# Step schedule around the shared output PSUM bank: order of output transpose, next-pair projection, and the final residual add

A Trainium2 kernel in raw Bass, reviewed for correctness before it was run.

## The reference

~~~python
import numpy as np
import jax
import jax.numpy as jnp
def _softmax(x, axis=-1):
    return jax.nn.softmax(x, axis=axis)
def _gelu(x):
    return jax.nn.gelu(x, approximate=True)
def _silu(x):
    return jax.nn.silu(x)
def _sigmoid(x):
    return jax.nn.sigmoid(x)
def _layernorm(x, axis=-1, eps=1e-05):
    m = jnp.mean(x, axis=axis, keepdims=True)
    v = jnp.var(x, axis=axis, keepdims=True)
    return (x - m) / jnp.sqrt(v + eps)
def _scatter_add(tgt, idx, src, axis=0):
    return tgt.at[idx].add(src)
def _segment_sum(src, seg, n):
    return jax.ops.segment_sum(src, seg, n)
kernel_name = 'mk_adj_preln_d2_adj_r2_637f2f'
def setup_inputs(seed: int=0):
    np.random.seed(seed)
    _w = jnp.asarray
    def _rec_inputs():
        import jax
        import jax.numpy as jnp
        _gk = jax.random.key(seed)
        x = -0.0002928 + 1 * jax.random.normal(jax.random.fold_in(_gk, 1), (32, 256, 128), jnp.float32)
        _a = jax.random.bernoulli(jax.random.fold_in(_gk, 2), 0.03125, (32, 256, 256))
        _a = jnp.logical_or(_a, jnp.swapaxes(_a, -1, -2))
        _a = jnp.logical_or(_a, jnp.eye(256, dtype=bool))
        _af = _a.astype(jnp.float32)
        _af = _af * jax.random.uniform(jax.random.fold_in(_gk, 3), (32, 256, 256), jnp.float32, 0.05, 1)
        adj = _af
        return (x, adj)
    x, adj = _rec_inputs()
    def _L0_gnn_setup():
        import jax, jax.numpy as jnp
        import numpy as np
        key = jax.random.key(seed)
        k1, k2, k3, k4 = jax.random.split(key, 4)
        B, N, F_in, F_out = (8, 1024, 128, 128)
        inp = jax.random.normal(k1, (B, N, F_in), dtype=jnp.float32)
        adj = jax.random.uniform(k2, (B, N, N), dtype=jnp.float32)
        stdv = 1.0 / np.sqrt(F_out)
        weight = jax.random.uniform(k3, (F_in, F_out), dtype=jnp.float32, minval=-stdv, maxval=stdv)
        bias = jax.random.uniform(k4, (F_out,), dtype=jnp.float32, minval=-stdv, maxval=stdv)
        return {'input': inp, 'adj': adj, 'weight': weight, 'bias': bias}
    _L0_gnn_all = _L0_gnn_setup()
    _L0_gnn_in = {k: v for k, v in _L0_gnn_all.items() if k in ('weight', 'bias')}
    del _L0_gnn_all
    def _L1_gnn_setup():
        import jax, jax.numpy as jnp
        import numpy as np
        from jax import lax
        DIM = 128
        EPS = 1e-05
        def _bn(h, g, b, m, v):
            scale = g / jnp.sqrt(v + EPS)
            return h * scale[None, :, None] + (b - m * scale)[None, :, None]
        def _conv1d(h, w, pad):
            return lax.conv_general_dilated(h, w, window_strides=(1,), padding=[(pad, pad)], dimension_numbers=('NCH', 'OIH', 'NCH'))
        key = jax.random.key(seed)
        ks = jax.random.split(key, 16)
        bs, n, d = (16, 1024, DIM)
        s = 0.05
        return {'x': jax.random.normal(ks[0], (bs, n, d), jnp.float32), 'mask': jnp.ones((bs, n, n), jnp.float32), 'w_se': jax.random.normal(ks[1], (3, d), jnp.float32) * s, 'b_se': jnp.zeros((3,), jnp.float32), 'conv1_w': jax.random.normal(ks[2], (d, d, 1), jnp.float32) * s, 'bn1_g': jnp.ones((d,), jnp.float32), 'bn1_b': jnp.zeros((d,), jnp.float32), 'bn1_m': jnp.zeros((d,), jnp.float32), 'bn1_v': jnp.ones((d,), jnp.float32), 'conv2_w': jax.random.normal(ks[3], (d, d, 17), jnp.float32) * s, 'bn2_g': jnp.ones((d,), jnp.float32), 'bn2_b': jnp.zeros((d,), jnp.float32), 'bn2_m': jnp.zeros((d,), jnp.float32), 'bn2_v': jnp.ones((d,), jnp.float32), 'w_msg': jax.random.normal(ks[4], (d, d), jnp.float32) * s, 'b_msg': jnp.zeros((d,), jnp.float32), 'w_ih': jax.random.normal(ks[5], (3 * d, 2 * d), jnp.float32) * s, 'b_ih': jnp.zeros((3 * d,), jnp.float32), 'w_hh': jax.random.normal(ks[6], (3 * d, d), jnp.float32) * s, 'b_hh': jnp.zeros((3 * d,), jnp.float32)}
    _L1_gnn_all = _L1_gnn_setup()
    _L1_gnn_in = {k: v for k, v in _L1_gnn_all.items() if k in ('w_se', 'b_se', 'conv1_w', 'bn1_g', 'bn1_b', 'bn1_m', 'bn1_v', 'conv2_w', 'bn2_g', 'bn2_b', 'bn2_m', 'bn2_v', 'w_msg', 'b_msg', 'w_ih', 'b_ih', 'w_hh', 'b_hh')}
    del _L1_gnn_all
    return {'x': x, 'adj': adj, 'L0_gnn_weight': _L0_gnn_in['weight'], 'L0_gnn_bias': _L0_gnn_in['bias'], 'L1_gnn_w_se': _L1_gnn_in['w_se'], 'L1_gnn_b_se': _L1_gnn_in['b_se'], 'L1_gnn_conv1_w': _L1_gnn_in['conv1_w'], 'L1_gnn_bn1_g': _L1_gnn_in['bn1_g'], 'L1_gnn_bn1_b': _L1_gnn_in['bn1_b'], 'L1_gnn_bn1_m': _L1_gnn_in['bn1_m'], 'L1_gnn_bn1_v': _L1_gnn_in['bn1_v'], 'L1_gnn_conv2_w': _L1_gnn_in['conv2_w'], 'L1_gnn_bn2_g': _L1_gnn_in['bn2_g'], 'L1_gnn_bn2_b': _L1_gnn_in['bn2_b'], 'L1_gnn_bn2_m': _L1_gnn_in['bn2_m'], 'L1_gnn_bn2_v': _L1_gnn_in['bn2_v'], 'L1_gnn_w_msg': _L1_gnn_in['w_msg'], 'L1_gnn_b_msg': _L1_gnn_in['b_msg'], 'L1_gnn_w_ih': _L1_gnn_in['w_ih'], 'L1_gnn_b_ih': _L1_gnn_in['b_ih'], 'L1_gnn_w_hh': _L1_gnn_in['w_hh'], 'L1_gnn_b_hh': _L1_gnn_in['b_hh']}
def reference(x, adj, L0_gnn_weight, L0_gnn_bias, L1_gnn_w_se, L1_gnn_b_se, L1_gnn_conv1_w, L1_gnn_bn1_g, L1_gnn_bn1_b, L1_gnn_bn1_m, L1_gnn_bn1_v, L1_gnn_conv2_w, L1_gnn_bn2_g, L1_gnn_bn2_b, L1_gnn_bn2_m, L1_gnn_bn2_v, L1_gnn_w_msg, L1_gnn_b_msg, L1_gnn_w_ih, L1_gnn_b_ih, L1_gnn_w_hh, L1_gnn_b_hh):
    import jax
    import jax.numpy as jnp
    def _L0_gnn_ref(input, adj, weight, bias):
        import jax, jax.numpy as jnp
        import numpy as np
        d = adj.sum(axis=1) ** (-0.5)
        adj_norm = d[:, :, None] * adj * d[:, None, :]
        support = jnp.einsum('bnf,fo->bno', input, weight)
        output = jnp.einsum('bnm,bmo->bno', adj_norm, support) + bias
        return output
    def _L1_gnn_ref(x, mask, w_se, b_se, conv1_w, bn1_g, bn1_b, bn1_m, bn1_v, conv2_w, bn2_g, bn2_b, bn2_m, bn2_v, w_msg, b_msg, w_ih, b_ih, w_hh, b_hh):
        import jax, jax.numpy as jnp
        import numpy as np
        from jax import lax
        DIM = 128
        EPS = 1e-05
        def _bn(h, g, b, m, v):
            scale = g / jnp.sqrt(v + EPS)
            return h * scale[None, :, None] + (b - m * scale)[None, :, None]
        def _conv1d(h, w, pad):
            return lax.conv_general_dilated(h, w, window_strides=(1,), padding=[(pad, pad)], dimension_numbers=('NCH', 'OIH', 'NCH'))
        d = x.shape[-1]
        xc = jnp.transpose(x, (0, 2, 1))
        h = _bn(_conv1d(xc, conv1_w, 0), bn1_g, bn1_b, bn1_m, bn1_v)
        h = jax.nn.relu(h)
        h = _bn(_conv1d(h, conv2_w, 8), bn2_g, bn2_b, bn2_m, bn2_v)
        x_conv = jnp.transpose(jax.nn.relu(h + xc), (0, 2, 1))
        s = x @ w_se.T + b_se
        sq = jnp.sum(s * s, axis=-1)
        dist = sq[:, :, None] + sq[:, None, :] - 2.0 * jnp.einsum('bnd,bmd->bnm', s, s)
        A = jnp.exp(-dist) * mask
        msg = jax.nn.relu(x @ w_msg.T + b_msg)
        x_nmp = jnp.einsum('bnm,bmd->bnd', A, msg)
        x_in = jnp.concatenate([x_conv, x_nmp], axis=-1)
        gi = x_in @ w_ih.T + b_ih
        gh = x @ w_hh.T + b_hh
        gi_r, gi_z, gi_n = (gi[..., :d], gi[..., d:2 * d], gi[..., 2 * d:])
        gh_r, gh_z, gh_n = (gh[..., :d], gh[..., d:2 * d], gh[..., 2 * d:])
        r = jax.nn.sigmoid(gi_r + gh_r)
        z = jax.nn.sigmoid(gi_z + gh_z)
        nn_ = jnp.tanh(gi_n + r * gh_n)
        return (1.0 - z) * nn_ + z * x
    h = jnp.maximum(_layernorm(x, axis=-1), 0.0)
    x = x + _L0_gnn_ref(h, adj, L0_gnn_weight, L0_gnn_bias)
    h = jnp.maximum(_layernorm(x, axis=-1), 0.0)
    x = x + _L1_gnn_ref(h, adj, L1_gnn_w_se, L1_gnn_b_se, L1_gnn_conv1_w, L1_gnn_bn1_g, L1_gnn_bn1_b, L1_gnn_bn1_m, L1_gnn_bn1_v, L1_gnn_conv2_w, L1_gnn_bn2_g, L1_gnn_bn2_b, L1_gnn_bn2_m, L1_gnn_bn2_v, L1_gnn_w_msg, L1_gnn_b_msg, L1_gnn_w_ih, L1_gnn_b_ih, L1_gnn_w_hh, L1_gnn_b_hh)
    return x
_drawn_inputs = setup_inputs
def setup_inputs(seed=0):
    import zlib
    import numpy as np
    out = dict(_drawn_inputs(seed))
    spreads = {'L1_gnn_b_se': (0.0, 2.0),
     'L1_gnn_bn1_g': (1.0, 0.6),
     'L1_gnn_bn1_b': (0.0, 0.347),
     'L1_gnn_bn1_m': (0.0, 0.327),
     'L1_gnn_bn1_v': (1.0, 0.6),
     'L1_gnn_bn2_g': (1.0, 0.6),
     'L1_gnn_bn2_b': (0.0, 0.624),
     'L1_gnn_bn2_m': (0.0, 0.522),
     'L1_gnn_bn2_v': (1.0, 0.6),
     'L1_gnn_b_msg': (0.0, 0.1),
     'L1_gnn_b_ih': (0.0, 0.283),
     'L1_gnn_b_hh': (0.0, 0.409)}
    factors = {}
    for name, (base, spread) in spreads.items():
        noise = np.random.default_rng([zlib.crc32(name.encode()), seed]).standard_normal(out[name].shape)
        drawn = base * np.exp(spread * noise) if base else spread * noise
        out[name] = jnp.asarray(drawn.astype(out[name].dtype))
    for name, factor in factors.items():
        out[name] = (out[name] * factor).astype(out[name].dtype)
    return out
~~~

## The kernel before

This version gave wrong values:

~~~text
output 0 (32, 256, 128): relative error 9.702e-01 (under 2e-2 is asked for); farthest at (17, 2, 27): -3.56158447265625 for 3.468430519104004
~~~

~~~python
from contextlib import ExitStack
import concourse.bass as bass
from concourse import mybir
P = 128
TAPS = 17
PAD = TAPS // 2
LN_EPS = 1e-5
BN_EPS = 1e-5
F32 = mybir.dt.float32
F32R = mybir.dt.float32r
ACT = mybir.ActivationFunctionType
ALU = mybir.AluOpType
BN1_G, BN1_B, BN1_M, BN1_V, BN2_G, BN2_B, BN2_M, BN2_V, IH_R, IH_Z, IH_N, HH_R, HH_Z, HH_N = range(14)
ROW_BIAS0, ROW_BMSG = range(2)
def build_program(nc, x, adj, w0_in, w1_in, w2_in, wse_in, bse_in, wmsg_in, wih_in, whh_in, cols_in, rows_in, y):
    B, N, D = x.shape
    assert D == P and N == 2 * P and B % 2 == 0
    PAIRS = B // 2
    TILES = 2 * N // P
    NT = N // P
    COLS = 2 * N
    KQ = 3 * 32
    W0 = 0
    W1 = W0 + P
    WS = W1 + P
    WM = WS + KQ
    WHH = WM + P
    WIH = WHH + 3 * P
    W2 = WIH + 6 * P
    WEND = W2 + TAPS * P
    with ExitStack() as ctx:
        def sb(name, shape, dt=F32):
            return ctx.enter_context(nc.sbuf_tensor(name, shape, dt))
        def sem(name):
            return ctx.enter_context(nc.semaphore(name))
        bank = [ctx.enter_context(nc.psum_tensor(f"bank{b}", [P, COLS], F32)) for b in range(8)]
        ps_c1, ps_s, ps_msg, ps_u, ps_conv, ps_out = bank[4], bank[5], bank[6], bank[1], bank[0], bank[7]
        ps_kernel, ps_yT, ps_hT, ps_adjT = bank[2:4], bank[7], bank[1], bank[2:4]
        ps_nmp, ps_ghn, ps_r, ps_z, ps_gin = bank[5], bank[7], bank[4], bank[6], bank[0]
        w_f = sb("w_f", [P, WEND])
        w_hi = sb("w_hi", [P, WEND], F32R)
        w_lo = sb("w_lo", [P, WEND], F32R)
        cols = sb("cols", [P, 14])
        rows = sb("rows", [P, 2, P])
        bse = sb("bse", [KQ, 1])
        bn_scale_row = sb("bn_scale_row", [P, 2, P])
        bn_scale_col = sb("bn_scale_col", [P, 2])
        bn_shift = sb("bn_shift", [P, 2])
        gate_bias = sb("gate_bias", [P, 3])
        minus_half = sb("minus_half", [P, 2, TILES])
        ones = sb("ones", [P, P])
        bn_diag = sb("bn_diag", [P, 2, P])
        ident = sb("ident", [P, P])
        X = [sb(f"X{q}", [P, TILES, P]) for q in range(2)]
        ADJ = [sb(f"ADJ{q}", [P, 2, NT, N]) for q in range(2)]
        adjT = [sb(f"adjT{q}", [P, 2, NT, N]) for q in range(2)]
        stats0 = sb("stats0", [P, TILES, 6])
        parts0 = sb("parts0", [P, TILES, 5])
        mean0 = sb("mean0", [P, TILES])
        powers0 = sb("powers0", [P, 2, TILES])
        roots0 = sb("roots0", [P, 2, TILES])
        scale0 = sb("scale0", [P, TILES])
        deg = [sb(f"deg{q}", [P, TILES]) for q in range(2)]
        xn0 = sb("xn0", [P, TILES, P])
        h0 = sb("h0", [P, TILES, P])
        uT_hi = sb("uT_hi", [P, COLS], F32R)
        uT_lo = sb("uT_lo", [P, COLS], F32R)
        xb = sb("xb", [P, TILES, P])
        X1 = [sb(f"X1_{q}", [P, TILES, P]) for q in range(2)]
        stats1 = sb("stats1", [P, TILES, 6])
        parts1 = sb("parts1", [P, TILES, 5])
        mean1 = sb("mean1", [P, TILES])
        power1 = sb("power1", [P, TILES])
        rstd1 = sb("rstd1", [P, TILES])
        xn1 = sb("xn1", [P, TILES, P])
        hT = [sb(f"hT{q}", [P, COLS]) for q in range(2)]
        hT_hi = [sb(f"hT_hi{q}", [P, COLS], F32R) for q in range(2)]
        hT_lo = [sb(f"hT_lo{q}", [P, COLS], F32R) for q in range(2)]
        c1 = sb("c1", [P, COLS])
        c1_hi = sb("c1_hi", [P, 2, N + 2 * PAD], F32R)
        c1_lo = sb("c1_lo", [P, 2, N + 2 * PAD], F32R)
        kL = sb("kL", [KQ, COLS])
        kR = sb("kR", [KQ, COLS])
        msg_b = sb("msg_b", [P, TILES, P])
        msg = sb("msg", [P, TILES, P])
        kern = sb("kern", [P, 2, NT, N])
        edges = sb("edges", [P, 2, NT, N])
        cr = sb("cr", [P, COLS])
        xc_hi = sb("xc_hi", [P, COLS], F32R)
        xc_lo = sb("xc_lo", [P, COLS], F32R)
        nmp_hi = sb("nmp_hi", [P, COLS], F32R)
        nmp_lo = sb("nmp_lo", [P, COLS], F32R)
        half_ghn = sb("half_ghn", [P, COLS])
        tanh_r = sb("tanh_r", [P, COLS])
        tanh_z = sb("tanh_z", [P, COLS])
        rg = sb("rg", [P, COLS])
        n_in = sb("n_in", [P, COLS])
        n_gate = sb("n_gate", [P, COLS])
        h_minus_n = sb("h_minus_n", [P, COLS])
        z_part = sb("z_part", [P, COLS])
        yT = sb("yT", [P, COLS])
        OUT = [sb(f"OUT{q}", [P, TILES, P]) for q in range(2)]
        weights_in = [sem(f"weights_in{c}") for c in range(3)]
        wse_zero, wse_in_place = sem("wse_zero"), sem("wse_in_place")
        pool_prep, dve_prep = sem("pool_prep"), sem("dve_prep")
        ident_ready, consts_ready = sem("ident_ready"), sem("consts_ready")
        weights_hi, weights_lo = sem("weights_hi"), sem("weights_lo")
        scaled, scaled_cols, diag_ready, bn_rows_done, vectors_ready = sem("scaled"), sem("scaled_cols"), sem("diag_ready"), sem("bn_rows_done"), sem("vectors_ready")
        x_loaded = [sem(f"x_loaded{q}") for q in range(2)]
        adj_loaded = [sem(f"adj_loaded{q}") for q in range(2)]
        y_stored = [sem(f"y_stored{q}") for q in range(2)]
        adjT_done, u_done, out_done, hT_done = sem("adjT_done"), sem("u_done"), sem("out_done"), sem("hT_done")
        c1_done, s_done, msg_done, conv_done = sem("c1_done"), sem("s_done"), sem("msg_done"), sem("conv_done")
        kernel_done, nmp_done, ghn_done = sem("kernel_done"), sem("nmp_done"), sem("ghn_done")
        r_done, z_done, gin_done, yT_done = sem("r_done"), sem("z_done"), sem("gin_done"), sem("yT_done")
        adjT_copied, h0_ready, uT_hi_ready, hT_ready = sem("adjT_copied"), sem("h0_ready"), sem("uT_hi_ready"), sem("hT_ready")
        c1_ready, k_by_act, kern_ready, xc_hi_ready = sem("c1_ready"), sem("k_by_act"), sem("kern_ready"), sem("xc_hi_ready")
        nmp_hi_ready, half_ghn_ready = sem("nmp_hi_ready"), sem("half_ghn_ready")
        tanh_r_ready, tanh_z_ready, n_ready = sem("tanh_r_ready"), sem("tanh_z_ready"), sem("n_ready")
        stats0_ready, xn0_ready = sem("stats0_ready"), sem("xn0_ready")
        uT_lo_ready, x1_ready = sem("uT_lo_ready"), sem("x1_ready")
        stats1_ready, xn1_ready = sem("stats1_ready"), sem("xn1_ready")
        hT_hi_ready, c1_hi_ready, k_by_dve, msg_b_ready = sem("hT_hi_ready"), sem("c1_hi_ready"), sem("k_by_dve"), sem("msg_b_ready")
        edges_ready = sem("edges_ready")
        cr_ready, xc_lo_ready, nmp_lo_ready = sem("cr_ready"), sem("xc_lo_ready"), sem("nmp_lo_ready")
        rg_ready, n_in_ready, z_part_ready, yT_ready, out_ready = sem("rg_ready"), sem("n_in_ready"), sem("z_part_ready"), sem("yT_ready"), sem("out_ready")
        deg_ready, roots0_ready, scale0_ready, xb_ready = sem("deg_ready"), sem("roots0_ready"), sem("scale0_ready"), sem("xb_ready")
        rstd1_ready, hT_lo_ready, c1_lo_ready = sem("rstd1_ready"), sem("hT_lo_ready"), sem("c1_lo_ready")
        msg_ready, hn_ready = sem("msg_ready"), sem("hn_ready")
        def loads_of(n, q):
            return 8 * (n - q) + 16
        x_pairs = x.rearrange("(n b) (t p) d -> n p (b t) d", b=2, p=P)
        y_pairs = y.rearrange("(n b) (t p) d -> n p (b t) d", b=2, p=P)
        adj_pairs = adj.rearrange("(n b) (t p) m -> n p b t m", b=2, p=P)
        def sweep(eng, step):
            step(0, 0)
            steady = (PAIRS - 3) // 2 * 2
            with eng.Fori(1, 1 + steady, 2) as i:
                step(i, 1)
                step(i + 1, 0)
            for n in range(1 + steady, PAIRS):
                step(n, n % 2)
        def exists(n):
            return not isinstance(n, int) or 0 <= n < PAIRS
        block = ctx.enter_context(nc.Block())
        @block.sync
        def _(sp):
            def load(n, q):
                sp.dma_start(ADJ[q][:, 0], adj_pairs[n, :, 0]).then_inc(adj_loaded[q], 16)
                sp.dma_start(ADJ[q][:, 1], adj_pairs[n, :, 1]).then_inc(adj_loaded[q], 16)
                sp.dma_start(X[q][:], x_pairs[n]).then_inc(x_loaded[q], 16)
            for q in range(2):
                sp.sem_inc(y_stored[q], 16)
            load(0, 0)
            sp.dma_start(rows[:], rows_in.unsqueeze(0).broadcast_to([P, 2, P])).then_inc(weights_in[0], 16)
            sp.dma_start(w_f[:, W0:W0 + P], w0_in).then_inc(weights_in[0], 16)
            sp.dma_start(cols[:], cols_in).then_inc(weights_in[0], 16)
            load(1, 1)
            sp.dma_start(w_f[:, W2:WEND], w2_in).then_inc(weights_in[2], 16)
            def step(i, q):
                if exists(i + 2):
                    sp.wait_ge(adjT_done, 2 * (i + 1))
                    sp.wait_ge(xn0_ready, i + 1)
                    sp.wait_ge(xb_ready, i + 1)
                    load(i + 2, q)
                if exists(i - 1):
                    sp.wait_ge(out_ready, i)
                    sp.dma_start(y_pairs[i - 1], OUT[1 - q][:]).then_inc(y_stored[1 - q], 16)
            sweep(sp, step)
            sp.wait_ge(out_ready, PAIRS)
            sp.dma_start(y_pairs[PAIRS - 1], OUT[(PAIRS - 1) % 2][:]).then_inc(y_stored[(PAIRS - 1) % 2], 16)
            for q in range(2):
                sp.wait_ge(y_stored[q], 16 * (PAIRS // 2 + 1))
        @block.tensor
        def _(pe):
            def w(part, at, width=P):
                return part[:, at:at + width]
            def product(out, left, right, first, last):
                (lh, ll), (rh, rl) = left, right
                pe.matmul(out, lh, rh, start=first, stop=False)
                pe.matmul(out, ll, rh, start=False, stop=False)
                return pe.matmul(out, lh, rl, start=False, stop=last)
            def weight(at, width=P):
                return w(w_hi, at, width), w(w_lo, at, width)
            def transpose_adj(n, q):
                pe.wait_ge(adj_loaded[q], 2 * loads_of(n, q))
                for b in range(2):
                    pe_bank = ps_adjT[b][:].rearrange("p (m n) -> p m n", m=NT)
                    for mt in range(NT):
                        for nt in range(NT):
                            last = pe.transpose(pe_bank[:, mt, nt * P:(nt + 1) * P],
                                                ADJ[q][:, b, nt, mt * P:(mt + 1) * P], ident[:])
                    last.then_inc(adjT_done, 1)
            def aggregate(n, q):
                pe.wait_ge(h0_ready, n + 1)
                pe.wait_ge(adjT_copied, 4 * (n + 1))
                for b in range(2):
                    for mt in range(NT):
                        last = pe.matmul(ps_u[:, b * N:(b + 1) * N], h0[:, b * NT + mt, :], adjT[q][:, b, mt, :],
                                         start=(mt == 0), stop=(mt == NT - 1))
                last.then_inc(u_done, 1)
            def project(n):
                pe.wait_ge(uT_lo_ready, n + 1)
                for t in range(TILES):
                    c = slice(t * P, (t + 1) * P)
                    last = product(ps_out[:, c], (uT_hi[:, c], uT_lo[:, c]), weight(W0), True, True)
                last.then_inc(out_done, 1)
            def transpose_h(n):
                pe.wait_ge(xn1_ready, n + 1)
                for t in range(TILES):
                    last = pe.transpose(ps_hT[:, t * P:(t + 1) * P], xn1[:, t, :], ident[:])
                last.then_inc(hT_done, 1)
            def transpose_y(n):
                pe.wait_ge(yT_ready, n + 1)
                for t in range(TILES):
                    last = pe.transpose(ps_yT[:, t * P:(t + 1) * P], yT[:, t * P:(t + 1) * P], ident[:])
                last.then_inc(yT_done, 1)
            def head(n, q):
                hp = (hT_hi[q][:], hT_lo[q][:])
                pe.wait_ge(hT_hi_ready, n + 1)
                pe.wait_ge(hT_lo_ready, n + 1)
                if exists(n - 1):
                    pe.wait_ge(tanh_r_ready, n)
                product(ps_c1[:], weight(W1), hp, True, True).then_inc(c1_done, 1)
                product(ps_s[0:KQ, :], weight(WS, KQ), hp, True, True).then_inc(s_done, 1)
                if exists(n - 1):
                    pe.wait_ge(tanh_z_ready, n)
                for t in range(TILES):
                    c = slice(t * P, (t + 1) * P)
                    last = product(ps_msg[:, c], (hT_hi[q][:, c], hT_lo[q][:, c]), weight(WM), True, True)
                last.then_inc(msg_done, 1)
            def conv(n, a, b):
                for k in range(a, b):
                    part, tap = divmod(k, TAPS)
                    if k == 0:
                        pe.wait_ge(c1_hi_ready, n + 1)
                        if exists(n - 1):
                            pe.wait_ge(n_in_ready, n)
                    if k == 2 * TAPS:
                        pe.wait_ge(c1_lo_ready, n + 1)
                    left = w(w_lo if part == 1 else w_hi, W2 + tap * P)
                    right = (c1_lo if part == 2 else c1_hi)[:, :, tap:tap + N]
                    last = pe.matmul(ps_conv[:].rearrange("p (b n) -> p b n", b=2), left, right,
                                     start=(k == 0), stop=(k == 3 * TAPS - 1))
                if b == 3 * TAPS:
                    last.then_inc(conv_done, 1)
            def distances(n):
                pe.wait_ge(k_by_act, 3 * (n + 1))
                pe.wait_ge(k_by_dve, n + 1)
                for b in range(2):
                    for mt in range(NT):
                        c = b * N + mt * P
                        last = pe.matmul(ps_kernel[b][:, mt * N:(mt + 1) * N], kL[:, c:c + P], kR[:, b * N:(b + 1) * N],
                                         start=True, stop=True)
                    last.then_inc(kernel_done, 1)
            def messages(n):
                pe.wait_ge(edges_ready, 2 * (n + 1))
                pe.wait_ge(msg_ready, n + 1)
                for b in range(2):
                    for mt in range(NT):
                        last = pe.matmul(ps_nmp[:, b * N:(b + 1) * N], msg[:, b * NT + mt, :], edges[:, b, mt, :],
                                         start=(mt == 0), stop=(mt == NT - 1))
                last.then_inc(nmp_done, 1)
            def gates(n, q):
                hp, cp, mp = (hT_hi[q][:], hT_lo[q][:]), (xc_hi[:], xc_lo[:]), (nmp_hi[:], nmp_lo[:])
                r, z, g = 0, P, 2 * P
                product(ps_ghn[:], weight(WHH + g), hp, True, True).then_inc(ghn_done, 1)
                product(ps_r[:], weight(WHH + r), hp, True, False)
                product(ps_z[:], weight(WHH + z), hp, True, False)
                pe.wait_ge(xc_hi_ready, n + 1)
                pe.wait_ge(xc_lo_ready, n + 1)
                product(ps_r[:], weight(WIH + r), cp, False, False)
                pe.wait_ge(nmp_hi_ready, n + 1)
                pe.wait_ge(nmp_lo_ready, n + 1)
                product(ps_r[:], weight(WIH + 3 * P + r), mp, False, True).then_inc(r_done, 1)
                product(ps_z[:], weight(WIH + z), cp, False, False)
                product(ps_z[:], weight(WIH + 3 * P + z), mp, False, True).then_inc(z_done, 1)
                product(ps_gin[:], weight(WIH + g), cp, True, False)
                product(ps_gin[:], weight(WIH + 3 * P + g), mp, False, True).then_inc(gin_done, 1)
            pe.wait_ge(ident_ready, 1)
            transpose_adj(0, 0)
            aggregate(0, 0)
            pe.wait_ge(weights_lo, 1)
            project(0)
            transpose_h(0)
            transpose_adj(1, 1)
            pe.wait_ge(diag_ready, 2)
            pe.matmul(ps_conv[:, 0:2 * P], ones[:], bn_diag[:].rearrange("p v o -> p (v o)"),
                      start=True, stop=True).then_inc(bn_rows_done, 1)
            pe.wait_ge(weights_lo, 3)
            pe.wait_ge(consts_ready, 7)
            def step(i, q):
                head(i, q)
                if exists(i + 1):
                    pe.wait_ge(hT_ready, i + 1)
                    aggregate(i + 1, 1 - q)
                conv(i, 0, 10)
                if exists(i + 1):
                    if exists(i - 1):
                        pe.wait_ge(half_ghn_ready, i)
                    project(i + 1)
                conv(i, 10, 16)
                distances(i)
                conv(i, 16, 36)
                if exists(i - 1):
                    if exists(i + 1):
                        pe.wait_ge(x1_ready, i + 2)
                    transpose_y(i - 1)
                conv(i, 36, 3 * TAPS)
                if exists(i + 1):
                    transpose_h(i + 1)
                pe.wait_ge(kern_ready, 2 * (i + 1))
                if exists(i + 2):
                    transpose_adj(i + 2, q)
                messages(i)
                if exists(i - 1):
                    pe.wait_ge(out_ready, i)
                elif exists(i + 1):
                    pe.wait_ge(x1_ready, i + 2)
                gates(i, q)
            sweep(pe, step)
            transpose_y(PAIRS - 1)
        @block.scalar
        def _(act):
            act.dma_start(w_f[:, W1:W1 + P], w1_in).then_inc(weights_in[1], 16)
            act.dma_start(w_f[:, WM:WM + P], wmsg_in).then_inc(weights_in[1], 16)
            act.dma_start(w_f[:, WHH:WIH], whh_in).then_inc(weights_in[1], 16)
            act.dma_start(w_f[:, WIH:W2].rearrange("p (c g) -> p c g", c=2), wih_in).then_inc(weights_in[1], 16)
            act.wait_ge(wse_zero, 2)
            for g in range(3):
                act.dma_start(w_f[:, WS + 32 * g:WS + 32 * g + 3], wse_in).then_inc(wse_in_place, 16)
                act.dma_start(bse[32 * g:32 * g + 3, :], bse_in).then_inc(wse_in_place, 16)
            def copy_adj(n, q):
                for b in range(2):
                    act.wait_ge(adjT_done, 2 * n + b + 1)
                    if b == 0:
                        act.wait_ge(roots0_ready, n)
                    for mt in range(NT):
                        t = b * NT + mt
                        act.activation(adjT[q][:, b, mt, :], ps_adjT[b][:, mt * N:(mt + 1) * N], ACT.Copy,
                                       accum_out=powers0[:, 1, t:t + 1]).then_inc(adjT_copied, 1)
            def relu_h0(n):
                act.wait_ge(xn0_ready, n + 1)
                act.activation(h0[:], xn0[:], ACT.Relu).then_inc(h0_ready, 1)
            def copy_u(n):
                act.wait_ge(u_done, n + 1)
                act.activation(uT_hi[:], ps_u[:], ACT.Copy).then_inc(uT_hi_ready, 1)
            def relu_h(n, q):
                act.wait_ge(hT_done, n + 1)
                act.activation(hT[q][:], ps_hT[:], ACT.Relu).then_inc(hT_ready, 1)
            copy_adj(0, 0)
            relu_h0(0)
            copy_u(0)
            relu_h(0, 0)
            copy_adj(1, 1)
            relu_h0(1)
            act.wait_ge(wse_in_place, 96)
            act.wait_ge(vectors_ready, 4)
            act.wait_ge(consts_ready, 7)
            def step(i, q):
                act.wait_ge(c1_done, i + 1)
                act.activation(c1[:], ps_c1[:], ACT.Relu, bias=bn_shift[:, 0:1]).then_inc(c1_ready, 1)
                act.wait_ge(s_done, i + 1)
                act.activation(kL[0:32, :], ps_s[0:32, :], ACT.Identity, bias=bse[0:32, :]).then_inc(k_by_act, 1)
                act.activation(kL[32:64, :], ps_s[32:64, :], ACT.Square, bias=bse[32:64, :]).then_inc(k_by_act, 1)
                act.activation(kR[64:96, :], ps_s[64:96, :], ACT.Square, bias=bse[64:96, :]).then_inc(k_by_act, 1)
                if exists(i + 1):
                    copy_u(i + 1)
                for b in range(2):
                    act.wait_ge(kernel_done, 2 * i + b + 1)
                    act.activation(kern[:, b], ps_kernel[b][:].rearrange("p (m n) -> p m n", m=NT),
                                   ACT.Exp).then_inc(kern_ready, 1)
                if exists(i + 1):
                    relu_h(i + 1, 1 - q)
                act.wait_ge(cr_ready, i + 1)
                act.activation(xc_hi[:], cr[:], ACT.Relu).then_inc(xc_hi_ready, 1)
                if exists(i + 2):
                    copy_adj(i + 2, q)
                act.wait_ge(nmp_done, i + 1)
                act.activation(nmp_hi[:], ps_nmp[:], ACT.Copy).then_inc(nmp_hi_ready, 1)
                act.wait_ge(ghn_done, i + 1)
                act.activation(half_ghn[:], ps_ghn[:], ACT.Identity, bias=gate_bias[:, 2:3],
                               scale=0.5).then_inc(half_ghn_ready, 1)
                if exists(i + 2):
                    relu_h0(i + 2)
                act.wait_ge(r_done, i + 1)
                act.activation(tanh_r[:], ps_r[:], ACT.Tanh, bias=gate_bias[:, 0:1],
                               scale=0.5).then_inc(tanh_r_ready, 1)
                act.wait_ge(z_done, i + 1)
                act.activation(tanh_z[:], ps_z[:], ACT.Tanh, bias=gate_bias[:, 1:2],
                               scale=0.5).then_inc(tanh_z_ready, 1)
                act.wait_ge(n_in_ready, i + 1)
                act.activation(n_gate[:], n_in[:], ACT.Tanh, bias=cols[:, IH_N:IH_N + 1]).then_inc(n_ready, 1)
            sweep(act, step)
        @block.vector
        def _(dve):
            def norm_stats(n, source, stats, parts, mean, power, stats_sem):
                for t in range(TILES):
                    dve.bn_stats(stats[:, t, :], source[:, t, :]).then_inc(stats_sem, 1)
                even, odd = stats[:, :, 0:3], stats[:, :, 3:6]
                dve.wait_ge(stats_sem, 10 * n + 4)
                dve.tensor_tensor(parts[:, :, 0:2], even[:, :, 1:3], odd[:, :, 1:3], ALU.add).then_inc(stats_sem, 1)
                dve.tensor_tensor(parts[:, :, 2], even[:, :, 1], odd[:, :, 1], ALU.subtract).then_inc(stats_sem, 1)
                dve.wait_ge(stats_sem, 10 * n + 6)
                dve.tensor_scalar(mean[:], parts[:, :, 0], 0.5, None, ALU.mult).then_inc(stats_sem, 1)
                dve.scalar_tensor_tensor(out=parts[:, :, 3], in0=parts[:, :, 2], scalar=0.25, in1=parts[:, :, 2],
                                         op0=ALU.mult, op1=ALU.mult).then_inc(stats_sem, 1)
                dve.tensor_scalar(parts[:, :, 4], parts[:, :, 1], 1.0 / P, LN_EPS,
                                  ALU.mult, ALU.add).then_inc(stats_sem, 1)
                dve.wait_ge(stats_sem, 10 * n + 9)
                dve.tensor_tensor(power, parts[:, :, 3], parts[:, :, 4], ALU.add).then_inc(stats_sem, 1)
            def stats_x(n, q):
                dve.wait_ge(x_loaded[q], loads_of(n, q))
                norm_stats(n, X[q], stats0, parts0, mean0, powers0[:, 0, :], stats0_ready)
            def norm_x(n, q):
                dve.wait_ge(scale0_ready, n + 1)
                for t in range(TILES):
                    last = dve.tensor_scalar(xn0[:, t, :], X[q][:, t, :], mean0[:, t:t + 1], scale0[:, t:t + 1],
                                             ALU.subtract, ALU.mult)
                last.then_inc(xn0_ready, 1)
            def split_u(n):
                dve.wait_ge(uT_hi_ready, n + 1)
                dve.tensor_tensor(uT_lo[:], ps_u[:], uT_hi[:].bitcast(F32), ALU.subtract).then_inc(uT_lo_ready, 1)
            def residual0(n, q):
                dve.wait_ge(out_done, n + 1)
                dve.wait_ge(xb_ready, n + 1)
                dve.wait_ge(deg_ready, n + 1)
                for t in range(TILES):
                    last = dve.scalar_tensor_tensor(out=X1[q][:, t, :], in0=ps_out[:, t * P:(t + 1) * P],
                                                    scalar=deg[q][:, t:t + 1], in1=xb[:, t, :],
                                                    op0=ALU.mult, op1=ALU.add)
                last.then_inc(x1_ready, 1)
                dve.wait_ge(x1_ready, n + 1)
                norm_stats(n, X1[q], stats1, parts1, mean1, power1[:], stats1_ready)
            def norm_x1(n, q):
                dve.wait_ge(rstd1_ready, n + 1)
                for t in range(TILES):
                    last = dve.tensor_scalar(xn1[:, t, :], X1[q][:, t, :], mean1[:, t:t + 1], rstd1[:, t:t + 1],
                                             ALU.subtract, ALU.mult)
                last.then_inc(xn1_ready, 1)
            def split_h(n, q):
                dve.wait_ge(hT_ready, n + 1)
                dve.tensor_copy(hT_hi[q][:], hT[q][:]).then_inc(hT_hi_ready, 1)
            dve.memset(minus_half[:], -0.5).then_inc(dve_prep, 1)
            dve.memset(ones[:], 1.0).then_inc(consts_ready, 1)
            dve.memset(w_f[:, WS:WS + KQ], 0.0).then_inc(wse_zero, 1)
            dve.memset(bse[:], 0.0).then_inc(wse_zero, 1)
            dve.memset(kL[64:96, :], -1.0).then_inc(consts_ready, 1)
            dve.memset(kR[32:64, :], -1.0).then_inc(consts_ready, 1)
            for part in (c1_hi, c1_lo):
                dve.memset(part[:, :, 0:PAD].bitcast(F32), 0.0).then_inc(consts_ready, 1)
                dve.memset(part[:, :, PAD + N:].bitcast(F32), 0.0).then_inc(consts_ready, 1)
            stats_x(0, 0)
            norm_x(0, 0)
            dve.wait_ge(weights_in[0], 48)
            dve.tensor_copy(w_hi[:, W0:W1], w_f[:, W0:W1]).then_inc(weights_hi, 1)
            dve.wait_ge(weights_hi, 1)
            dve.tensor_tensor(w_lo[:, W0:W1], w_f[:, W0:W1], w_hi[:, W0:W1].bitcast(F32),
                              ALU.subtract).then_inc(weights_lo, 1)
            split_u(0)
            residual0(0, 0)
            dve.wait_ge(x_loaded[1], loads_of(1, 1))
            norm_x1(0, 0)
            split_h(0, 0)
            stats_x(1, 1)
            norm_x(1, 1)
            dve.wait_ge(scaled_cols, 3)
            dve.wait_ge(ident_ready, 1)
            for v in range(2):
                dve.tensor_scalar(bn_diag[:, v, :], ident[:], bn_scale_col[:, v:v + 1], None, ALU.mult).then_inc(diag_ready, 1)
            dve.wait_ge(bn_rows_done, 1)
            dve.tensor_copy(bn_scale_row[:], ps_conv[:, 0:2 * P].rearrange("p (v o) -> p v o", v=2)).then_inc(scaled, 1)
            dve.wait_ge(scaled, 1)
            dve.wait_ge(weights_in[1], 64)
            dve.wait_ge(wse_in_place, 96)
            dve.tensor_tensor(w_f[:, W1:WS], w_f[:, W1:WS], bn_scale_row[:, 0, :], ALU.mult).then_inc(scaled, 1)
            dve.wait_ge(scaled, 2)
            dve.tensor_copy(w_hi[:, W1:W2], w_f[:, W1:W2]).then_inc(weights_hi, 1)
            dve.wait_ge(weights_hi, 2)
            dve.tensor_tensor(w_lo[:, W1:W2], w_f[:, W1:W2], w_hi[:, W1:W2].bitcast(F32),
                              ALU.subtract).then_inc(weights_lo, 1)
            dve.wait_ge(weights_in[2], 16)
            w2_taps = w_f[:, W2:WEND].rearrange("p (k o) -> p k o", k=TAPS)
            dve.tensor_tensor(w2_taps, w2_taps, bn_scale_row[:, 1, :].unsqueeze(1).broadcast_to([P, TAPS, P]),
                              ALU.mult).then_inc(scaled, 1)
            dve.wait_ge(scaled, 3)
            dve.tensor_copy(w_hi[:, W2:WEND], w_f[:, W2:WEND]).then_inc(weights_hi, 1)
            dve.wait_ge(weights_hi, 3)
            dve.tensor_tensor(w_lo[:, W2:WEND], w_f[:, W2:WEND], w_hi[:, W2:WEND].bitcast(F32),
                              ALU.subtract).then_inc(weights_lo, 1)
            def mix(n, q):
                dve.wait_ge(hn_ready, n + 1)
                dve.wait_ge(tanh_z_ready, n + 1)
                dve.scalar_tensor_tensor(out=z_part[:], in0=tanh_z[:], scalar=1.0, in1=h_minus_n[:],
                                         op0=ALU.add, op1=ALU.mult).then_inc(z_part_ready, 1)
                dve.wait_ge(z_part_ready, n + 1)
                dve.scalar_tensor_tensor(out=yT[:], in0=z_part[:], scalar=0.5, in1=n_gate[:],
                                         op0=ALU.mult, op1=ALU.add).then_inc(yT_ready, 1)
            def finish(n, q):
                dve.wait_ge(yT_done, n + 1)
                dve.wait_ge(y_stored[q], loads_of(n, q))
                dve.tensor_tensor(OUT[q][:], ps_yT[:].rearrange("p (t d) -> p t d", t=TILES), X1[q][:],
                                  ALU.add).then_inc(out_ready, 1)
            def step(i, q):
                dve.wait_ge(c1_ready, i + 1)
                dve.tensor_copy(c1_hi[:, :, PAD:PAD + N], c1[:].rearrange("p (b n) -> p b n", b=2)).then_inc(c1_hi_ready, 1)
                dve.wait_ge(k_by_act, 3 * i + 1)
                dve.tensor_scalar(kR[0:32, :], ps_s[0:32, :], bse[0:32, :], 2.0, ALU.add, ALU.mult).then_inc(k_by_dve, 1)
                dve.wait_ge(msg_done, i + 1)
                dve.tensor_tensor(msg_b[:], ps_msg[:].rearrange("p (t d) -> p t d", t=TILES),
                                  rows[:, ROW_BMSG, :].unsqueeze(1).broadcast_to([P, TILES, P]),
                                  ALU.add).then_inc(msg_b_ready, 1)
                if exists(i - 1):
                    mix(i - 1, 1 - q)
                if exists(i + 1):
                    split_u(i + 1)
                    residual0(i + 1, 1 - q)
                    norm_x1(i + 1, 1 - q)
                for b in range(2):
                    dve.wait_ge(kern_ready, 2 * i + b + 1)
                    dve.tensor_tensor(edges[:, b], kern[:, b], adjT[q][:, b], ALU.mult).then_inc(edges_ready, 1)
                if exists(i + 2):
                    stats_x(i + 2, q)
                if exists(i - 1):
                    finish(i - 1, 1 - q)
                if exists(i + 1):
                    split_h(i + 1, 1 - q)
                dve.wait_ge(conv_done, i + 1)
                dve.scalar_tensor_tensor(out=cr[:], in0=ps_conv[:], scalar=bn_shift[:, 1:2], in1=hT[q][:],
                                         op0=ALU.add, op1=ALU.add).then_inc(cr_ready, 1)
                dve.wait_ge(xc_hi_ready, i + 1)
                dve.scalar_tensor_tensor(out=xc_lo[:], in0=cr[:], scalar=0.0, in1=xc_hi[:].bitcast(F32),
                                         op0=ALU.max, op1=ALU.subtract).then_inc(xc_lo_ready, 1)
                dve.wait_ge(nmp_hi_ready, i + 1)
                dve.tensor_tensor(nmp_lo[:], ps_nmp[:], nmp_hi[:].bitcast(F32), ALU.subtract).then_inc(nmp_lo_ready, 1)
                if exists(i + 2):
                    norm_x(i + 2, q)
                dve.wait_ge(half_ghn_ready, i + 1)
                dve.wait_ge(tanh_r_ready, i + 1)
                dve.scalar_tensor_tensor(out=rg[:], in0=tanh_r[:], scalar=1.0, in1=half_ghn[:],
                                         op0=ALU.add, op1=ALU.mult).then_inc(rg_ready, 1)
                dve.wait_ge(rg_ready, i + 1)
                dve.wait_ge(gin_done, i + 1)
                dve.tensor_tensor(n_in[:], ps_gin[:], rg[:], ALU.add).then_inc(n_in_ready, 1)
            sweep(dve, step)
            mix(PAIRS - 1, (PAIRS - 1) % 2)
            finish(PAIRS - 1, (PAIRS - 1) % 2)
        @block.gpsimd
        def _(pool):
            def roots_x(n, q):
                pool.wait_ge(stats0_ready, 10 * (n + 1))
                pool.wait_ge(adjT_copied, TILES * (n + 1))
                pool.tensor_tensor(roots0[:], powers0[:], minus_half[:], ALU.pow).then_inc(roots0_ready, 1)
                pool.wait_ge(roots0_ready, n + 1)
                pool.tensor_tensor(scale0[:], roots0[:, 0, :], roots0[:, 1, :], ALU.mult).then_inc(scale0_ready, 1)
                pool.tensor_copy(deg[q][:], roots0[:, 1, :]).then_inc(deg_ready, 1)
            def bias_x(n, q):
                pool.wait_ge(x_loaded[q], loads_of(n, q))
                pool.tensor_tensor(xb[:], X[q][:], rows[:, ROW_BIAS0, :].unsqueeze(1).broadcast_to([P, TILES, P]),
                                   ALU.add).then_inc(xb_ready, 1)
            def root_x1(n):
                pool.wait_ge(stats1_ready, 10 * (n + 1))
                pool.tensor_tensor(rstd1[:], power1[:], minus_half[:, 0, 0:TILES], ALU.pow).then_inc(rstd1_ready, 1)
            def split_h(n, q):
                pool.wait_ge(hT_hi_ready, n + 1)
                pool.tensor_tensor(hT_lo[q][:], hT[q][:], hT_hi[q][:].bitcast(F32), ALU.subtract).then_inc(hT_lo_ready, 1)
            pool.memset(ident[:], 0.0).then_inc(pool_prep, 1)
            pool.wait_ge(pool_prep, 1)
            pool.affine_select(out=ident[:], in_=ident[:], compare_op=ALU.not_equal, fill=1.0, base=0,
                               pattern=[[-1, P]], channel_multiplier=1).then_inc(ident_ready, 1)
            pool.wait_ge(dve_prep, 1)
            roots_x(0, 0)
            pool.wait_ge(weights_in[0], 48)
            bias_x(0, 0)
            pool.tensor_scalar(bn_scale_col[:], cols[:, BN1_V:BN2_V + 1:BN2_V - BN1_V], BN_EPS, None,
                               ALU.add).then_inc(pool_prep, 1)
            root_x1(0)
            pool.wait_ge(pool_prep, 2)
            pool.tensor_tensor(bn_scale_col[:], bn_scale_col[:], minus_half[:, 0, 0:2], ALU.pow).then_inc(scaled_cols, 2)
            pool.wait_ge(scaled_cols, 2)
            pool.tensor_tensor(bn_scale_col[:], bn_scale_col[:], cols[:, BN1_G:BN2_G + 1:BN2_G - BN1_G],
                               ALU.mult).then_inc(scaled_cols, 1)
            split_h(0, 0)
            roots_x(1, 1)
            pool.wait_ge(scaled_cols, 3)
            pool.tensor_tensor(bn_shift[:], bn_scale_col[:], cols[:, BN1_M:BN2_M + 1:BN2_M - BN1_M],
                               ALU.mult).then_inc(scaled_cols, 1)
            pool.wait_ge(scaled_cols, 4)
            pool.tensor_tensor(bn_shift[:], cols[:, BN1_B:BN2_B + 1:BN2_B - BN1_B], bn_shift[:],
                               ALU.subtract).then_inc(vectors_ready, 1)
            pool.tensor_tensor(gate_bias[:, 0:2], cols[:, IH_R:IH_Z + 1], cols[:, HH_R:HH_Z + 1],
                               ALU.add).then_inc(scaled_cols, 1)
            pool.wait_ge(scaled_cols, 5)
            pool.tensor_scalar(gate_bias[:, 0:2], gate_bias[:, 0:2], 0.5, None, ALU.mult).then_inc(vectors_ready, 1)
            pool.tensor_scalar(gate_bias[:, 2:3], cols[:, HH_N:HH_N + 1], 0.5, None, ALU.mult).then_inc(vectors_ready, 2)
            def subtract_n(n, q):
                pool.wait_ge(n_ready, n + 1)
                pool.tensor_tensor(h_minus_n[:], hT[q][:], n_gate[:], ALU.subtract).then_inc(hn_ready, 1)
            def step(i, q):
                if exists(i - 1):
                    subtract_n(i - 1, 1 - q)
                pool.wait_ge(c1_hi_ready, i + 1)
                pool.tensor_tensor(c1_lo[:, :, PAD:PAD + N], c1[:].rearrange("p (b n) -> p b n", b=2),
                                   c1_hi[:, :, PAD:PAD + N].bitcast(F32), ALU.subtract).then_inc(c1_lo_ready, 1)
                pool.wait_ge(msg_b_ready, i + 1)
                if exists(i + 1):
                    bias_x(i + 1, 1 - q)
                pool.tensor_scalar(msg[:], msg_b[:], 0.0, None, ALU.max).then_inc(msg_ready, 1)
                if exists(i + 1):
                    root_x1(i + 1)
                    split_h(i + 1, 1 - q)
                if exists(i + 2):
                    roots_x(i + 2, q)
            sweep(pool, step)
            subtract_n(PAIRS - 1, (PAIRS - 1) % 2)
def kernel(x, adj, L0_gnn_weight, L0_gnn_bias, L1_gnn_w_se, L1_gnn_b_se, L1_gnn_conv1_w, L1_gnn_bn1_g, L1_gnn_bn1_b,
           L1_gnn_bn1_m, L1_gnn_bn1_v, L1_gnn_conv2_w, L1_gnn_bn2_g, L1_gnn_bn2_b, L1_gnn_bn2_m, L1_gnn_bn2_v,
           L1_gnn_w_msg, L1_gnn_b_msg, L1_gnn_w_ih, L1_gnn_b_ih, L1_gnn_w_hh, L1_gnn_b_hh):
    import numpy as np
    import concourse.bacc as bacc
    from concourse.bass_utils import run_bass_kernel_spmd
    def a(v):
        return np.asarray(v)
    conv2 = np.transpose(a(L1_gnn_conv2_w), (1, 2, 0)).reshape(P, TAPS * P)
    w_ih = np.transpose(a(L1_gnn_w_ih).T.reshape(2, P, 3 * P), (1, 0, 2))
    b_ih = a(L1_gnn_b_ih).reshape(3, P)
    b_hh = a(L1_gnn_b_hh).reshape(3, P)
    cols = np.stack([a(L1_gnn_bn1_g), a(L1_gnn_bn1_b), a(L1_gnn_bn1_m), a(L1_gnn_bn1_v),
                     a(L1_gnn_bn2_g), a(L1_gnn_bn2_b), a(L1_gnn_bn2_m), a(L1_gnn_bn2_v),
                     b_ih[0], b_ih[1], b_ih[2], b_hh[0], b_hh[1], b_hh[2]], axis=1)
    rows = np.stack([a(L0_gnn_bias), a(L1_gnn_b_msg)], axis=0)
    arrays = {
        "in_x": a(x),
        "in_adj": a(adj),
        "in_w0": a(L0_gnn_weight),
        "in_w1": a(L1_gnn_conv1_w)[:, :, 0].T,
        "in_w2": conv2,
        "in_wse": a(L1_gnn_w_se).T,
        "in_bse": a(L1_gnn_b_se).reshape(-1, 1),
        "in_wmsg": a(L1_gnn_w_msg).T,
        "in_wih": w_ih,
        "in_whh": a(L1_gnn_w_hh).T,
        "in_cols": cols,
        "in_rows": rows,
    }
    arrays = {name: np.ascontiguousarray(v) for name, v in arrays.items()}
    nc = bacc.Bacc("TRN2", target_bir_lowering=False, num_devices=1)
    args = [nc.dram_tensor(name, list(v.shape), mybir.dt.from_np(v.dtype), kind="ExternalInput").ap()
            for name, v in arrays.items()]
    out = nc.dram_tensor("out_y", list(arrays["in_x"].shape), F32, kind="ExternalOutput").ap()
    build_program(nc, *args, out)
    result = run_bass_kernel_spmd(nc, [arrays], core_ids=[0])
    return result.results[0]["out_y"]
~~~

## The change

The change retires pair `i-1` before pair `i+1` enters the same parity buffers. TensorE transposes the previous gate output early in the convolution, and VectorE adds the residual straight after `mix`. Only then does TensorE project the next pair into the same PSUM bank, after which VectorE rewrites `X1`. The convolution is cut at 8, 13 and 18 instead of 10, 16 and 36, so that it covers the waits this introduces.

~~~diff
--- before.py
+++ after.py
@@ -293,31 +293,30 @@
                 head(i, q)
                 if exists(i + 1):
                     pe.wait_ge(hT_ready, i + 1)
                     aggregate(i + 1, 1 - q)
-                conv(i, 0, 10)
+                conv(i, 0, 8)
+                if exists(i - 1):
+                    pe.wait_ge(half_ghn_ready, i)
+                    transpose_y(i - 1)
+                conv(i, 8, 13)
                 if exists(i + 1):
                     if exists(i - 1):
-                        pe.wait_ge(half_ghn_ready, i)
+                        pe.wait_ge(out_ready, i)
                     project(i + 1)
-                conv(i, 10, 16)
+                conv(i, 13, 18)
                 distances(i)
-                conv(i, 16, 36)
-                if exists(i - 1):
-                    if exists(i + 1):
-                        pe.wait_ge(x1_ready, i + 2)
-                    transpose_y(i - 1)
-                conv(i, 36, 3 * TAPS)
+                conv(i, 18, 3 * TAPS)
                 if exists(i + 1):
                     transpose_h(i + 1)
                 pe.wait_ge(kern_ready, 2 * (i + 1))
                 if exists(i + 2):
                     transpose_adj(i + 2, q)
                 messages(i)
-                if exists(i - 1):
+                if exists(i + 1):
+                    pe.wait_ge(x1_ready, i + 2)
+                else:
                     pe.wait_ge(out_ready, i)
-                elif exists(i + 1):
-                    pe.wait_ge(x1_ready, i + 2)
                 gates(i, q)
             sweep(pe, step)
             transpose_y(PAIRS - 1)
         @block.scalar
@@ -511,8 +510,9 @@
                                   rows[:, ROW_BMSG, :].unsqueeze(1).broadcast_to([P, TILES, P]),
                                   ALU.add).then_inc(msg_b_ready, 1)
                 if exists(i - 1):
                     mix(i - 1, 1 - q)
+                    finish(i - 1, 1 - q)
                 if exists(i + 1):
                     split_u(i + 1)
                     residual0(i + 1, 1 - q)
                     norm_x1(i + 1, 1 - q)
@@ -520,10 +520,8 @@
                     dve.wait_ge(kern_ready, 2 * i + b + 1)
                     dve.tensor_tensor(edges[:, b], kern[:, b], adjT[q][:, b], ALU.mult).then_inc(edges_ready, 1)
                 if exists(i + 2):
                     stats_x(i + 2, q)
-                if exists(i - 1):
-                    finish(i - 1, 1 - q)
                 if exists(i + 1):
                     split_h(i + 1, 1 - q)
                 dve.wait_ge(conv_done, i + 1)
                 dve.scalar_tensor_tensor(out=cr[:], in0=ps_conv[:], scalar=bn_shift[:, 1:2], in1=hT[q][:],
~~~

## The check

The check is the build for the chip, then a run in the instruction-level simulator with its race detector on. The run must end, and the outputs must be finite and agree with the reference within bounds. The ways it can end:

A. it passes
B. a data race: two accesses to the same memory (SBUF, PSUM or DRAM) that nothing orders, a PSUM bank conflict among them
C. a semaphore race: a wait that different increments can meet, or an increment or clear that is not ordered with a wait and can change what the wait sees
D. deadlock or hang: instructions wait on each other for ever, whether the build finds the cycle, the simulator stops, or the run times out
E. NaN or inf turns up in an output or on the way
F. wrong values: finite, but they differ from the reference by more than the check allows
G. a read of memory that was never written or still holds another tile's data, or an access out of bounds
H. the build refuses the kernel: no space, an operand or instruction that the hardware rules do not allow, or a check of the builder such as low-precision accumulation
I. the chip stops the program with an error

## The review, before the run

**`X1` parity buffer (highest risk).** `finish(i-1, 1-q)` reads `X1[1-q]`, and `residual0(i+1, 1-q)` writes the same buffer.
- The old order ran `residual0` first, so pairs 0 to 13 were output with the residual of pair n+2.
- Two unrelated unit normals differ by about 1.41σ. Over 14/16 of the output, against an output norm near 1.36, that gives about 0.97. The reported 0.970 therefore fits this one fault.
- In the new order `finish` increments `out_ready` to i. TensorE waits for it before `project(i+1)`, and VectorE waits for `out_done` i+2 before writing `X1`. This orders the write after the read.

**Bank 7 (`ps_out`, `ps_yT`, `ps_ghn`).** Each step has these transitions:
- `ps_ghn(i-1)` is read by ScalarE. `pe.wait_ge(half_ghn_ready, i)` precedes `transpose_y(i-1)`.
- `ps_yT` is read by `finish`. `pe.wait_ge(out_ready, i)` precedes `project(i+1)`.
- `ps_out` is read by `residual0`. `pe.wait_ge(x1_ready, i + 2)` precedes `gates(i)`.
- In step 0, `project(1)` has no explicit bank wait. It needs `uT_lo_ready` 2, which VectorE issues after it has waited on `x1_ready` 1, so `ps_out` of pair 0 has been read.
- In step 15 there is no projection. The `else` branch waits `out_ready` 15, which covers `finish(14)`.
- The closing `transpose_y(15)` needs `yT_ready` 16, which follows `tanh_z` and therefore the read of `half_ghn`.

**Deadlock, one steady trip.**
- VectorE reaches `mix(i-1)` after `c1_ready`, `k_by_act` and `msg_done`. All of these come from `head(i)` and ScalarE's first operations.
- `hn_ready` i needs GpSimd to have ended step i-1, whose inputs are all from step i-1 or earlier.
- `finish` needs `yT_done` i. TensorE gets there after `head(i)`, `aggregate(i+1)` and eight taps, which need `c1_hi_ready` i+1 (already issued) and step i-1 values.
- VectorE then runs `split_u(i+1)`, which needs `copy_u(i+1)`; the aggregate is already issued. TensorE, holding `out_ready` i, projects, and `residual0` continues.
- `distances(i)` sits behind the projection, but nothing before the projection waits for `kern`. No cycle is found.

**Store path.** `y_stored[q]` starts at 16. `finish(n)` needs 8(n-q)+16, so pair 2 needs 32 (store of pair 0) and pair 15 needs 128 = 16 + 7·16. The store of pair i-3 is issued in SP step i-2 and does not depend on step i. The final wait is 144 = 16 + 8·16.

**Counts.** PAIRS is 16, the loop covers steps 1 to 12, and steps 13 to 15 are unrolled. `yT_done`, `out_ready` and `x1_ready` each rise by one per pair, for 16 in total. The prologue supplies pair 0 of `x1_ready`. Each is incremented by one engine, so no foreign increment can meet a wait.

**Other banks.**
- Bank 1: `hT_ready` precedes the aggregate, and `xn1_ready` follows `split_u`.
- Bank 0: `n_in_ready` precedes tap 0, and `xc_lo_ready` precedes `ps_gin`.
- Banks 2 and 3: `adjT_copied` precedes `distances`, and `kern_ready` precedes the adjacency transpose.
- Banks 4, 5 and 6 keep their old guards.

**SBUF reuse.**
- `yT` is rewritten by the next `mix`, after `finish` has waited for its transpose.
- `hT[1-q]` is rewritten only after `hn_ready` has passed through `mix`, `norm_x1` and `transpose_h`.
- `adjT[q]` against `edges` still relies on `cr_ready` following `edges` in VectorE order, as before.

**Convolution split.** 0–8, 8–13, 13–18 and 18–51 cover all 51 products once. `k == 34` and the `conv_done` increment both fall in the last piece, and no interleaved work touches bank 0.

**Numerics.** The normalization, column degree, distance expansion, batch-norm fold and tanh form of the sigmoid all agree with the reference. They are untouched, and the earlier run was finite.

**Least trust:** the three-way reuse of bank 7 around `project(i+1)`, and the chance that the large old error hid a smaller one.

A 87%, B 4%, C 1%, D 3%, E 0.5%, F 3.5%, G 0.5%, H 0.4%, I 0.1%.
Forecast: A.

## The result

The version passed the check.

## Why

**The fault that was repaired.** `X1` has two buffers, so pairs `i-1` and `i+1` share `X1[1-q]`. In the earlier version VectorE ran `residual0(i + 1, 1 - q)`, which writes that buffer, and only later in the same step ran `finish(i - 1, 1 - q)`, which reads it. Step 1 rewrites the buffer of pair 0 and step 14 that of pair 13, so pairs 0 to 13 got the residual of pair n+2. Pairs 14 and 15 escaped, because no later pair rewrites their buffers.

The values were finite and wrong, at 9.702e-01. The farthest point is in batch 17, which is pair 8 and lies in the damaged range. VectorE did both accesses in its own order, so the old sequence was a fixed wrong order.

Moving `finish` directly behind `mix` puts the read first. The change to the TensorE schedule makes that position reachable.

**Bank 7.** It carries `ps_ghn`, then `ps_yT`, then `ps_out`, then `ps_ghn` again.
- The `half_ghn` read precedes the transpose through `pe.wait_ge(half_ghn_ready, i)`. `yT_ready` also implies it, since VectorE waited for `half_ghn_ready` before `rg`.
- The `finish` read precedes the projection through `pe.wait_ge(out_ready, i)`.
- The `residual0` read precedes `gates(i, q)` through `pe.wait_ge(x1_ready, i + 2)`.
- Step 15 has no projection, so its `else` branch waits for `out_ready` 15.

**No cycle.** In code order VectorE has `mix(i-1)`, `finish(i-1)`, `split_u(i+1)`, `residual0(i+1)`. TensorE has eight taps, `transpose_y(i-1)`, five taps, `project(i+1)`.
- `finish` waits for `yT_done` i, which TensorE gives before it projects.
- The projection waits for `out_ready` i and `uT_lo_ready` i+2, which VectorE gives before `residual0`.
- `residual0` waits for `out_done` i+2, which the projection gives.

The eight taps need `c1_hi_ready` i+1, issued earlier in the same VectorE step, and `n_in_ready` i from the step before.

**Other orders, judged from the code (not run).** The first two would deadlock; the third would not break bank 7.
- Moving only `finish`: TensorE would wait in `project(i+1)` for `uT_lo_ready` i+2, ahead of `transpose_y(i-1)`. VectorE would stand in `finish`, ahead of `split_u(i+1)`, waiting for `yT_done` i. Each holds what the other needs.
- Moving only the TensorE lines: the projection would wait for `out_ready` i. VectorE would stand in `residual0`, ahead of `finish`, waiting for `out_done` i+2.
- Keeping the old `if exists(i - 1)` order before `gates`: in steps 1 to 14 TensorE would wait there only for `out_ready`, which is already met. The read of `ps_out` would still come first, because `transpose_h(i + 1)`, earlier in the same step, waits for `xn1_ready` i+2, and VectorE gives that after it has waited for `x1_ready` i+2 in `residual0`.

**Counts.** The four convolution pieces cover products 0 to 50 once. Pair 15 in `finish` needs `y_stored` at 128, which is 16 at the start and seven stores.

**Not settled.** No run leaves out a single wait, so which waits are needed is open. `uT_lo_ready` i+2 comes after `finish` in VectorE order, so the `out_ready` wait before the projection may be partly redundant. The final error and the run time are not shown.

## On a chip

The pass comes from the simulator, and no chip run is shown, so speed and the chip's own error are open. The Trainium skill's page on PSUM says that two engines on one bank and quadrant at once raise an error and spoil data on the chip; the code keeps bank 7 apart by semaphores, and this rests on the code, that page and the simulator's race detector only.

## The review in hindsight

The forecast was right. The deciding step was to name the old fault as an order fault on `X1[1-q]`, and then to follow the new order in both engines: `finish` before `residual0` on VectorE, `transpose_y` before `project` on TensorE. The step-by-step walk through one steady trip then excluded the cycle, which was the real danger of moving a consumer ahead of its producer's next turn.

One support was weaker than it looked. "An output norm near 1.36" has no source in the code or the tool message. It is about the value that makes 1.41 times the root of 14/16 come out at 0.97, so the agreement with 9.702e-01 is no independent check. The location of the farthest point, batch 17 in pair 8, was printed and is a firmer sign, though alone it does not prove the cause.

The review also says that the wait on `out_ready` orders the write of `X1` after the read. That chain is sound. VectorE's own program order also puts `finish` first, and the same wait guards bank 7.

## What to carry to other kernels

When a buffer rotates by parity, check that the last read for pair n stands before the first write for pair n+2 in the code of the engine that does both. A wrong order there can give finite wrong values, as the earlier run here did. When such a read is moved earlier, list the waits of both engines in code order and move the producer of its input as well, or the two may wait on each other. For a PSUM bank with several uses, name for every handover the semaphore that ends the last read, and look at the first and last trips separately.
